# A change to a kernel

A Trainium2 kernel in Tile for eight cores. Each change is traced through the code before it is run; then its result is given, and at the end why.

## The inputs

From the reference program:

~~~python
kernel_name = 'mk_seq_preln_d1_jaxref_r4_d73c2d'
_drawn_inputs = setup_float32
def setup_float32(seed: int=0):
    np.random.seed(seed)
    _w = jnp.asarray
    def _L0_attn_setup():
        import jax, jax.numpy as jnp
        import numpy as np
        D_MODEL = 256
        NUM_HEADS = 16
        B, S = (1, 1024)
        key = jax.random.key(0)
        kx, kq, kk, kv, ko = jax.random.split(key, 5)
        std = (1.0 / D_MODEL) ** 0.5
        def trunc(k):
            return std * jax.random.truncated_normal(k, -3.0, 3.0, (D_MODEL, D_MODEL), dtype=jnp.float32)
        return {'x': jax.random.normal(kx, (B, S, D_MODEL), dtype=jnp.float32), 'W_Q': trunc(kq), 'W_K': trunc(kk), 'W_V': trunc(kv), 'W_O': trunc(ko)}
    _L0_attn_in = _L0_attn_setup()
    def _L0_ffn_setup():
        import jax, jax.numpy as jnp
        import numpy as np
        HIDDEN = 256
        MOE_FF = 128
        SHARED_FF = 704
        NUM_EXPERTS = 16
        TOP_K = 2
        NORM_TOPK = True
        key = jax.random.key(0)
        ks = jax.random.split(key, 8)
        s = 0.02
        return {'layer_input': jax.random.normal(ks[0], (1, 512, HIDDEN), dtype=jnp.float32), 'gate_w': jax.random.normal(ks[1], (NUM_EXPERTS, HIDDEN), dtype=jnp.float32) * s, 'w_gate_up': jax.random.normal(ks[2], (NUM_EXPERTS, HIDDEN, 2 * MOE_FF), dtype=jnp.float32) * s, 'w_down': jax.random.normal(ks[3], (NUM_EXPERTS, MOE_FF, HIDDEN), dtype=jnp.float32) * s, 'shared_w_gate': jax.random.normal(ks[4], (SHARED_FF, HIDDEN), dtype=jnp.float32) * s, 'shared_w_up': jax.random.normal(ks[5], (SHARED_FF, HIDDEN), dtype=jnp.float32) * s, 'shared_w_down': jax.random.normal(ks[6], (HIDDEN, SHARED_FF), dtype=jnp.float32) * s, 'shared_gate_w': jax.random.normal(ks[7], (1, HIDDEN), dtype=jnp.float32) * s}
    _L0_ffn_in = _L0_ffn_setup()
    _d = {'L0_attn_x': _L0_attn_in['x'], 'L0_attn_W_Q': _L0_attn_in['W_Q'], 'L0_attn_W_K': _L0_attn_in['W_K'], 'L0_attn_W_V': _L0_attn_in['W_V'], 'L0_attn_W_O': _L0_attn_in['W_O'], 'L0_ffn_gate_w': _L0_ffn_in['gate_w'], 'L0_ffn_w_gate_up': _L0_ffn_in['w_gate_up'], 'L0_ffn_w_down': _L0_ffn_in['w_down'], 'L0_ffn_shared_w_gate': _L0_ffn_in['shared_w_gate'], 'L0_ffn_shared_w_up': _L0_ffn_in['shared_w_up'], 'L0_ffn_shared_w_down': _L0_ffn_in['shared_w_down'], 'L0_ffn_shared_gate_w': _L0_ffn_in['shared_gate_w']}
    _x0 = _d['L0_attn_x']
    _d['L0_attn_x'] = jax.random.normal(jax.random.fold_in(jax.random.key(0), 1), (8, 512, 256), dtype=_x0.dtype)
    del _x0
    return _d
def setup_float32(seed=0):
    import zlib
    import numpy as np
    out = dict(_drawn_inputs(seed))
    spreads = {}
    factors = {'L0_ffn_gate_w': 7.261,
     'L0_ffn_w_gate_up': 6.734,
     'L0_ffn_w_down': 6.73,
     'L0_ffn_shared_w_gate': 4.117,
     'L0_ffn_shared_w_up': 4.06,
     'L0_ffn_shared_w_down': 4.078,
     'L0_ffn_shared_gate_w': 8.0}
    for name, (base, spread) in spreads.items():
        noise = np.random.default_rng([zlib.crc32(name.encode()), seed]).standard_normal(out[name].shape)
        drawn = base * np.exp(spread * noise) if base else spread * noise
        out[name] = jnp.asarray(drawn.astype(out[name].dtype))
    for name, factor in factors.items():
        out[name] = (out[name] * factor).astype(out[name].dtype)
    return out
def setup_inputs():
    return {k: jnp.asarray(v).astype(jnp.bfloat16) for k, v in setup_float32(0).items()}
~~~

## The kernel

This version passes the check below.

~~~python
from contextlib import ExitStack
import concourse.bass as bass
import concourse.tile as tile
from concourse import mybir
from concourse.masks import make_identity
BF = mybir.dt.bfloat16
HF = mybir.dt.float16
F32 = mybir.dt.float32
ALU = mybir.AluOpType
ACT = mybir.ActivationFunctionType
P = 128
S = 512
D = 256
NT = 4
H = 16
E = 16
FF = 704
FB = 6
EPS = 1e-5
BIG = 3.0e38
SILU_FROM = 2
def input_shard_spec():
    return {"L0_attn_x": (("core_a", "core_b", "hbm"), None, None)}
class Kernel:
    def __init__(self, tc, ins, outs, ctx):
        self.tc, self.nc, self.ins, self.out = tc, tc.nc, ins, outs[0]
        self.pool = ctx.enter_context(tc.tile_pool(name="main", bufs=1))
        self.wk = ctx.enter_context(tc.tile_pool(name="work", bufs=2))
        self.dram = ctx.enter_context(tc.tile_pool(name="dram", bufs=1, space=bass.MemoryType.DRAM))
        self.ps = ctx.enter_context(tc.tile_pool(name="ps", bufs=1, space=bass.MemoryType.PSUM))
    def sb(self, shape, dt, name):
        return self.pool.tile(shape, dt, name=name)
    def gu(self, shape, dt):
        return self.ps.tile(shape, dt, name="gu", bufs=3)
    def load(self):
        nc, ins, sb = self.nc, self.ins, self.sb
        self.x = sb([P, NT, D], BF, "x")
        nc.sync.dma_start(out=self.x[:], in_=ins["L0_attn_x"][0].rearrange("(i p) d -> p i d", p=P))
        self.wraw = {}
        for k, eng in (("Q", nc.scalar), ("K", nc.scalar), ("V", nc.sync), ("O", nc.sync)):
            t = sb([P, 2, D], BF, "w" + k)
            eng.dma_start(out=t[:], in_=ins["L0_attn_W_" + k].rearrange("(t p) d -> p t d", p=P))
            self.wraw[k] = t
        self.sgr = sb([P, FB, D], BF, "sgr")
        self.sur = sb([P, FB, D], BF, "sur")
        for t, k in ((self.sgr, "L0_ffn_shared_w_gate"), (self.sur, "L0_ffn_shared_w_up")):
            nc.sync.dma_start(out=t[:, 0:5, :], in_=ins[k][0:640, :].rearrange("(t p) d -> p t d", p=P))
            nc.sync.dma_start(out=t[0:64, 5, :], in_=ins[k][640:FF, :])
        self.sdr = sb([P, 2, FF], BF, "sdr")
        nc.sync.dma_start(out=self.sdr[:], in_=ins["L0_ffn_shared_w_down"].rearrange("(t p) f -> p t f", p=P))
        self.gw = sb([32, D], BF, "gw")
        nc.vector.memset(self.gw[:], 0.0)
        nc.sync.dma_start(out=self.gw[0:E, :], in_=ins["L0_ffn_gate_w"][:, :])
        nc.sync.dma_start(out=self.gw[E : E + 1, :], in_=ins["L0_ffn_shared_gate_w"][:, :])
        self.wgu = sb([P, E, 2, 256], BF, "wgu")
        self.wdn = sb([P, E, D], BF, "wdn")
        for q in range(4):
            for e in range(4 * q, 4 * q + 4, 2):
                nc.sync.dma_start(
                    out=self.wgu[:, e : e + 2],
                    in_=ins["L0_ffn_w_gate_up"][e : e + 2].rearrange("e (k p) f -> p e k f", p=P),
                )
            nc.sync.dma_start(
                out=self.wdn[:, 4 * q : 4 * q + 4],
                in_=ins["L0_ffn_w_down"][4 * q : 4 * q + 4].rearrange("e f d -> f e d"),
            )
    def constants(self):
        nc, sb = self.nc, self.sb
        self.ident = sb([P, P], BF, "ident")
        make_identity(nc, self.ident[:])
        self.idh = sb([P, P], HF, "idh")
        nc.vector.tensor_copy(self.idh[:], self.ident[:])
        self.mhalf = sb([P, NT], F32, "mhalf")
        nc.vector.memset(self.mhalf[:], -0.5)
        self.wqT = sb([P, 2, H, 32], BF, "wqT")
        self.wkT = sb([P, 2, H, 32], BF, "wkT")
        nc.vector.memset(self.wqT[:], 0.0)
        nc.vector.memset(self.wkT[:], 0.0)
        self.vaug = sb([P, NT, H, 17], HF, "vaug")
        nc.vector.memset(self.vaug[:, :, :, 16:17], 1.0)
        self.causal = sb([P, P], BF, "causal")
        nc.gpsimd.memset(self.causal[:], 1.0)
        nc.gpsimd.affine_select(
            out=self.causal[:], in_=self.causal[:], pattern=[[1, P]],
            compare_op=ALU.is_ge, fill=0.0, base=0, channel_multiplier=-1,
        )
        self.sgT = sb([P, 2, FB * P], BF, "sgT")
        self.suT = sb([P, 2, FB * P], BF, "suT")
        self.sdT = sb([P, FB, D], BF, "sdT")
        for t in (self.sgT, self.suT):
            nc.gpsimd.memset(t[:, :, FF:], 0.0)
        nc.gpsimd.memset(self.sdT[64:P, FB - 1, :], 0.0)
        self.rep = [sb([P, 8], F32, f"rep{p}") for p in range(NT)]
        for p in range(NT):
            nc.gpsimd.memset(self.rep[p][:], BIG)
    def stats(self, x, n, tag):
        nc = self.nc
        st = self.wk.tile([P, n, 6], F32, name=tag + "st")
        mv = self.wk.tile([P, n, 2], F32, name=tag + "mv")
        rs = self.wk.tile([P, n], F32, name=tag + "rs")
        for i in range(n):
            nc.vector.bn_stats(out=st[:, i, :], in_=x[:, i, :])
        for i in range(n):
            nc.vector.bn_aggr(out=mv[:, i, :], in_=st[:, i, :])
        nc.vector.tensor_scalar(out=rs[:], in0=mv[:, :, 1], scalar1=EPS, scalar2=None, op0=ALU.add)
        nc.gpsimd.tensor_tensor(out=rs[:], in0=rs[:], in1=self.mhalf[:, 0:n], op=ALU.pow)
        return mv, rs
    def transposes(self, pt, pieces, ident=None):
        ident = ident or self.ident
        for i, src in pieces:
            r, c = src.shape
            self.nc.tensor.transpose(pt[0:c, i, 0:r], src, ident[0:r, 0:r])
    def qkv(self):
        nc, sb, ps = self.nc, self.sb, self.ps
        stat = [None] * NT
        for lo, hi in ((0, 1), (1, NT)):
            mv, rs = self.stats(self.x[:, lo:hi], hi - lo, f"ln1{lo}")
            for i in range(lo, hi):
                stat[i] = (mv[:, i - lo, 0:1], rs[:, i - lo : i - lo + 1])
        xn = sb([P, NT, D], HF, "xn")
        for k, dst in (("Q", self.wqT), ("K", self.wkT)):
            w = self.wraw[k]
            pt = self.gu([P, 8, P], BF)
            self.transposes(pt, [(2 * dk + o, w[:, o, dk * P : (dk + 1) * P]) for dk in range(2) for o in range(2)])
            for dk in range(2):
                nc.scalar.copy(
                    dst[:, dk, :, 0:16], pt[:, 2 * dk : 2 * dk + 2, :].rearrange("p t (h e) -> p (t h) e", e=16)
                )
        wvT = sb([P, 2, D], BF, "wvT")
        self.woT = sb([P, 2, D], BF, "woT")
        for k, dst in (("V", wvT), ("O", self.woT)):
            w = self.wraw[k]
            pt = self.gu([P, 8, P], BF)
            self.transposes(pt, [(2 * dk + o, w[:, o, dk * P : (dk + 1) * P]) for dk in range(2) for o in range(2)])
            nc.scalar.copy(dst[:].rearrange("p a b -> p (a b)"), pt[:, 0:4, :].rearrange("p a b -> p (a b)"))
        self.qT = [sb([P, 4, P], HF, f"qT{t}") for t in range(NT)]
        self.kT = [sb([P, 4, P], HF, f"kT{t}") for t in range(NT)]
        for t in range(NT):
            nc.vector.tensor_scalar(
                out=xn[:, t, :], in0=self.x[:, t, :], scalar1=stat[t][0], scalar2=stat[t][1],
                op0=ALU.subtract, op1=ALU.mult,
            )
            pt = self.gu([P, 8, P], HF)
            self.transposes(pt, [(dk, xn[:, t, dk * P : (dk + 1) * P]) for dk in range(2)], self.idh)
            xnT = self.wk.tile([P, 2, P], HF, name="xnT", bufs=4)
            nc.vector.tensor_copy(xnT[:], pt[:, 0:2, :])
            for wT, dst in ((self.wqT, self.qT), (self.wkT, self.kT)):
                pm = ps.tile([P, 4, P], F32, name="sc", bufs=3)
                for g in range(4):
                    for dk in range(2):
                        nc.tensor.matmul(
                            pm[:, g, :], lhsT=wT[:, dk, 4 * g : 4 * g + 4, :].rearrange("p h e -> p (h e)"),
                            rhs=xnT[:, dk, :], start=dk == 0, stop=dk == 1,
                        )
                if dst is self.qT:
                    nc.scalar.copy(dst[t][:], pm[:])
                else:
                    nc.vector.tensor_copy(dst[t][:], pm[:])
            pm = self.gu([P, S], F32)
            for dk in range(2):
                nc.tensor.matmul(
                    pm[:, 0:D], lhsT=xnT[:, dk, :], rhs=wvT[:, dk, :], start=dk == 0, stop=dk == 1,
                )
            nc.scalar.copy(self.vaug[:, t, :, 0:16], pm[:, 0:D].rearrange("p (h e) -> p h e", e=16))
            yield
    def ffn_weights(self):
        nc, sb = self.nc, self.sb
        self.gwT = sb([P, 2, 32], BF, "gwT")
        pt = self.gu([P, 8, P], BF)
        self.transposes(pt, [(dk, self.gw[:, dk * P : (dk + 1) * P]) for dk in range(2)])
        nc.vector.tensor_copy(self.gwT[:], pt[:, 0:2, 0:32])
        yield
        for src, dst in ((self.sgr, self.sgT), (self.sur, self.suT)):
            for dk in range(2):
                pt = self.gu([P, 8, P], BF)
                self.transposes(
                    pt, [(f, src[0 : P if f < 5 else 64, f, dk * P : (dk + 1) * P]) for f in range(FB)]
                )
                nc.vector.tensor_copy(dst[:, dk, 0:FF], pt[:].rearrange("p a b -> p (a b)")[:, 0:FF])
                yield
        for f0 in (0, 3):
            pt = self.gu([P, 8, P], BF)
            self.transposes(
                pt,
                [
                    ((f - f0) * 2 + t, self.sdr[:, t, f * P : f * P + (P if f < 5 else 64)])
                    for f in range(f0, f0 + 3) for t in range(2)
                ],
            )
            n = 3 if f0 == 0 else 2
            nc.vector.tensor_copy(
                self.sdT[:, f0 : f0 + n, :].rearrange("p f d -> p (f d)"),
                pt[:, 0 : 2 * n, :].rearrange("p a b -> p (a b)"),
            )
            if f0:
                nc.vector.tensor_copy(self.sdT[0:64, 5, :], pt[0:64, 4:6, :].rearrange("p a b -> p (a b)"))
            yield
    def attention(self, p):
        nc = self.nc
        py = self.ps.tile([P, H, 17], F32, name="py")
        self.py[p] = py
        nb = p + 1
        gs = {1: 4, 2: 2, 3: 1, 4: 1}[nb]
        first = True
        for u in range(4 // gs):
            for jp in (0, 2):
                scs = [self.ps.tile([P, gs, nb, P], F32, name="sc", bufs=3) for _ in range(2)]
                for gi in range(gs):
                    g = u * gs + gi
                    for kt in range(nb):
                        for j in (jp, jp + 1):
                            r = slice(32 * j, 32 * j + 32)
                            nc.tensor.matmul(
                                scs[j - jp][:, gi, kt, :], lhsT=self.kT[kt][r, g, :], rhs=self.qT[p][r, g, :],
                                start=True, stop=True,
                            )
                prs = []
                for j in (jp, jp + 1):
                    pr = self.wk.tile([P, gs, nb, P], BF, name="pr", bufs=6)
                    nc.scalar.activation(out=pr[:], in_=scs[j - jp][:], func=ACT.Exp, scale=0.25)
                    nc.vector.tensor_tensor(
                        out=pr[:, :, p, :], in0=pr[:, :, p, :],
                        in1=self.causal[:].unsqueeze(1).to_broadcast([P, gs, P]), op=ALU.mult,
                    )
                    prs.append(pr)
                yield
                for j in (jp, jp + 1):
                    for gi in range(gs):
                        g = u * gs + gi
                        for kt in range(nb):
                            nc.tensor.matmul(
                                py[:, 4 * g + j, :], lhsT=prs[j - jp][:, gi, kt, :],
                                rhs=self.vaug[:, kt, 4 * g + j, :],
                                start=first, stop=kt == nb - 1, skip_group_check=True,
                            )
                            first = False
                yield
    def chain(self, p):
        nc, wk = self.nc, self.wk
        py = self.py[p]
        rd = wk.tile([P, H], F32, name="rd")
        nc.vector.reciprocal(out=rd[:], in_=py[:, :, 16])
        yn = wk.tile([P, H, 16], HF, name="yn")
        nc.vector.tensor_tensor(
            out=yn[:], in0=py[:, :, 0:16], in1=rd[:].unsqueeze(2).to_broadcast([P, H, 16]), op=ALU.mult
        )
        yf = yn[:].rearrange("p h e -> p (h e)")
        pt = self.gu([P, 4, P], HF)
        self.transposes(pt, [(dk, yf[:, dk * P : (dk + 1) * P]) for dk in range(2)], self.idh)
        yT = wk.tile([P, 2, P], HF, name="yT")
        nc.vector.tensor_copy(yT[:], pt[:, 0:2, :])
        yield
        po = self.gu([P, D], F32)
        for g in range(2):
            nc.tensor.matmul(po[:], lhsT=yT[:, g, :], rhs=self.woT[:, g, :], start=g == 0, stop=g == 1)
        x1 = self.sb([P, 1, D], F32, f"x1_{p}")
        nc.vector.tensor_tensor(out=x1[:, 0, :], in0=po[:], in1=self.x[:, p, :], op=ALU.add)
        mv, rs = self.stats(x1, 1, "ln2")
        yield
        xh = wk.tile([P, D], HF, name="xh")
        nc.vector.tensor_scalar(
            out=xh[:], in0=x1[:, 0, :], scalar1=mv[:, 0, 0:1], scalar2=rs[:, 0:1], op0=ALU.subtract, op1=ALU.mult
        )
        pt = self.gu([P, 4, P], HF)
        self.transposes(pt, [(dk, xh[:, dk * P : (dk + 1) * P]) for dk in range(2)], self.idh)
        xT = self.sb([P, 2, P], HF, f"xT_{p}")
        nc.vector.tensor_copy(xT[:], pt[:, 0:2, :])
        yield
        pl = self.gu([P, 32], F32)
        for i in range(2):
            nc.tensor.matmul(pl[:], lhsT=xT[:, i, :], rhs=self.gwT[:, i, :], start=i == 0, stop=i == 1)
        lg = wk.tile([P, 32], F32, name="lg")
        nc.vector.tensor_copy(lg[:], pl[:])
        top = wk.tile([P, 8], F32, name="top")
        mr = wk.tile([P, E], F32, name="mr")
        th = wk.tile([P, 2], F32, name="th")
        tn = wk.tile([P, 1], F32, name="tn")
        w2 = self.sb([P, 2], F32, f"w2_{p}")
        f = 0.5 if p < SILU_FROM else 1.0
        nc.vector.max(out=top[:], in_=lg[:, 0:E])
        nc.vector.tensor_tensor(out=lg[:, E + 1 : E + 2], in0=top[:, 1:2], in1=top[:, 0:1], op=ALU.subtract)
        nc.scalar.activation(out=th[:], in_=lg[:, E : E + 2], func=ACT.Tanh, scale=0.5)
        nc.vector.tensor_copy(self.rep[p][:, 0:2], top[:, 0:2])
        nc.vector.match_replace(out=mr[:], in_to_replace=self.rep[p][:], in_values=lg[:, 0:E], imm_value=-BIG)
        nc.vector.tensor_scalar(
            out=w2[:], in0=th[:], scalar1=0.5 * f, scalar2=0.5 * f, op0=ALU.mult, op1=ALU.add
        )
        nc.vector.tensor_scalar(out=tn[:], in0=th[:, 1:2], scalar1=-f, scalar2=None, op0=ALU.mult)
        nc.vector.tensor_scalar(
            out=mr[:], in0=mr[:], scalar1=-BIG, scalar2=w2[:, 1:2], op0=ALU.is_equal, op1=ALU.mult
        )
        m1 = wk.tile([P, E], F32, name="m1")
        nc.vector.tensor_scalar(
            out=m1[:], in0=lg[:, 0:E], scalar1=top[:, 0:1], scalar2=tn[:, 0:1], op0=ALU.is_equal, op1=ALU.mult
        )
        cb = wk.tile([P, E], BF, name="cb")
        nc.vector.tensor_tensor(out=cb[:], in0=mr[:], in1=m1[:], op=ALU.add)
        cB = self.sb([P, E, P], BF, f"cB_{p}")
        self.st[p] = (x1, xT, w2, cB)
        yield
        if p == 0:
            for e in range(0, E, 4):
                pb = self.gu([P, 4, P], F32)
                for i in range(4):
                    nc.tensor.matmul(
                        pb[:, i, :], lhsT=cb[:, e + i : e + i + 1].to_broadcast([P, P]), rhs=self.ident[:],
                        start=True, stop=True,
                    )
                nc.scalar.copy(cB[:, e : e + 4, :], pb[:])
            return
        pc = self.gu([P, 4, P], BF)
        self.transposes(pc, [(0, cb[:])])
        cT = wk.tile([E, P], BF, name="cT")
        nc.vector.tensor_copy(cT[:], pc[0:E, 0, :])
        cd = self.dram.tile([E, P], BF, name=f"cd_{p}")
        nc.sync.dma_start(out=cd[:], in_=cT[:])
        nc.sync.dma_start(out=cB[:], in_=cd[:].partition_broadcast(P))
    def ffn(self, p):
        nc, wk = self.nc, self.wk
        x1, xT, w2, cB = self.st[p]
        units = [("s", f) for f in range(0, FB, 2)] + [("e", e) for e in range(0, E, 2)]
        for kind, b in units:
            gu = self.gu([P, 2, 2, P], F32)
            for i in range(2):
                for gi in range(2):
                    for dk in range(2):
                        if kind == "s":
                            w = (self.sgT, self.suT)[gi][:, dk, (b + i) * P : (b + i + 1) * P]
                        else:
                            w = self.wgu[:, b + i, dk, gi * P : (gi + 1) * P]
                        nc.tensor.matmul(
                            gu[:, gi, i, :], lhsT=w, rhs=xT[:, dk, :], start=dk == 0, stop=dk == 1
                        )
            h = wk.tile([P, 2, P], BF, name="h", bufs=4)
            if p < SILU_FROM:
                t = wk.tile([P, 2, P], HF, name="t", bufs=4)
                gg = wk.tile([P, 2, P], BF, name="gg", bufs=4)
                nc.scalar.activation(out=t[:], in_=gu[:, 0], func=ACT.Tanh, scale=0.5)
                nc.vector.tensor_copy(gg[:], gu[:, 1])
                nc.vector.tensor_tensor(out=gg[:], in0=gg[:], in1=gu[:, 0], op=ALU.mult)
                nc.vector.scalar_tensor_tensor(
                    out=h[:], in0=t[:], scalar=1.0, in1=gg[:], op0=ALU.add, op1=ALU.mult
                )
                if kind == "e":
                    h2 = wk.tile([P, 2, P], BF, name="h2", bufs=4)
                    nc.gpsimd.tensor_tensor(out=h2[:], in0=h[:], in1=cB[:, b : b + 2, :], op=ALU.mult)
                    h = h2
            else:
                t = wk.tile([P, 2, P], BF, name="s", bufs=4)
                nc.scalar.activation(out=t[:], in_=gu[:, 0], func=ACT.Silu)
                if kind == "e":
                    cu = wk.tile([P, 2, P], BF, name="cu", bufs=4)
                    nc.vector.tensor_tensor(out=cu[:], in0=gu[:, 1], in1=cB[:, b : b + 2, :], op=ALU.mult)
                    nc.gpsimd.tensor_tensor(out=h[:], in0=t[:], in1=cu[:], op=ALU.mult)
                else:
                    nc.vector.tensor_tensor(out=h[:], in0=gu[:, 1], in1=t[:], op=ALU.mult)
            if b == 0:
                acc = self.ps.tile([P, D], F32, name="acc", bufs=1)
            n = FB if kind == "s" else E
            for i in range(2):
                wd = self.sdT[:, b + i, :] if kind == "s" else self.wdn[:, b + i, :]
                nc.tensor.matmul(
                    acc[:], lhsT=h[:, i, :], rhs=wd, start=b + i == 0, stop=b + i == n - 1,
                )
            if kind == "s" and b + 2 == FB:
                r = wk.tile([P, D], F32, name="r")
                nc.vector.scalar_tensor_tensor(
                    out=r[:], in0=acc[:], scalar=w2[:, 0:1], in1=x1[:, 0, :], op0=ALU.mult, op1=ALU.add
                )
            yield
        ob = self.sb([P, D], BF, f"ob_{p}")
        self.ob[p] = ob
        nc.vector.tensor_tensor(out=ob[:], in0=acc[:], in1=r[:], op=ALU.add)
def run(*gens):
    lists = [(g, n) for g, n in gens]
    total = max(n for _, n in lists)
    done = [0] * len(lists)
    for step in range(total):
        for i, (g, n) in enumerate(lists):
            while done[i] < n and done[i] * total <= step * n:
                next(g, None)
                done[i] += 1
    for g, _ in lists:
        for _ in g:
            pass
def seq(*gens):
    for g in gens:
        yield from g()
def kernel(tc, ins, outs):
    nc = tc.nc
    with ExitStack() as ctx:
        k = Kernel(tc, ins, outs, ctx)
        k.py, k.st, k.ob = {}, {}, {}
        k.load()
        k.constants()
        every = [k.sb([P, 8, D], BF, f"every_{p}") for p in range(NT)]
        att = lambda p: (lambda: k.attention(p))
        chain = lambda p: (lambda: k.chain(p))
        ffn = lambda p: (lambda: k.ffn(p))
        qkv = k.qkv()
        next(qkv)
        run((k.attention(0), 4))
        next(qkv, None)
        run((seq(chain(0)), 5), (seq(att(1)), 8), (k.ffn_weights(), 7), (qkv, 3))
        with tc.collective(replica_groups=[list(range(8))], shared_outs=[e[:] for e in every], sems=NT) as cc:
            for p in range(NT):
                if p == 0:
                    run((ffn(0)(), 11), (seq(chain(1), att(2)), 5 + 16))
                elif p == 1:
                    run((ffn(1)(), 11), (seq(chain(2), att(3)), 5 + 16))
                elif p == 2:
                    run((ffn(2)(), 11), (seq(chain(3)), 5))
                else:
                    run((ffn(3)(), 11))
                inc = cc.remote_dma_broadcast_einops(
                    every[p][:], k.ob[p][:], remote_sem=cc.sems[p], repeat="R p f -> S p R f"
                )
                cc.wait_inc(cc.sems[p], inc, acquire=[every[p][:]])
                nc.sync.dma_start(
                    out=k.out[:, p * P : (p + 1) * P, :].rearrange("r p d -> p r d"), in_=every[p][:]
                )
~~~

## The check

Each version is built for the chip and then run in the instruction-level simulator with its race detector on. The run must end, and the outputs must be finite and agree with the reference within bounds. A version can fail by a data race, a semaphore race, a deadlock, NaN or inf, wrong values, a read of memory that it has not written, or a refusal by the build. The simulator fills memory that was never written with NaN and refuses most reads of bytes that still belong to an earlier tile. Tile gives a tile its slot at its first write; tiles of one tag take their slots in the order in which the code first writes them, while other ready work may be reordered; a deadlock over slots is found when the kernel is built.

## Change 1, to the kernel above

~~~diff
--- before.py
+++ after.py
@@ -64,6 +64,13 @@
                 out=self.wdn[:, 4 * q : 4 * q + 4],
                 in_=ins["L0_ffn_w_down"][4 * q : 4 * q + 4].rearrange("e f d -> f e d"),
             )
+    def warm(self, n):
+        nc = self.nc
+        z = self.sb([P, 256], BF, "warm")
+        nc.vector.memset(z[:], 0.0)
+        pm = self.ps.tile([P, D], F32, name="acc", bufs=1)
+        for _ in range(n):
+            nc.tensor.matmul(pm[:], lhsT=z[:, 0:P], rhs=z[:], start=True, stop=True)
     def constants(self):
         nc, sb = self.nc, self.sb
         self.ident = sb([P, P], BF, "ident")
@@ -332,28 +339,22 @@
                             gu[:, gi, i, :], lhsT=w, rhs=xT[:, dk, :], start=dk == 0, stop=dk == 1
                         )
             h = wk.tile([P, 2, P], BF, name="h", bufs=4)
+            t = wk.tile([P, 2, P], BF, name="t", bufs=4)
+            if kind == "e":
+                cu = wk.tile([P, 2, P], BF, name="cu", bufs=4)
+                nc.vector.tensor_tensor(out=cu[:], in0=gu[:, 1], in1=cB[:, b : b + 2, :], op=ALU.mult)
             if p < SILU_FROM:
-                t = wk.tile([P, 2, P], HF, name="t", bufs=4)
-                gg = wk.tile([P, 2, P], BF, name="gg", bufs=4)
-                nc.scalar.activation(out=t[:], in_=gu[:, 0], func=ACT.Tanh, scale=0.5)
-                nc.vector.tensor_copy(gg[:], gu[:, 1])
-                nc.vector.tensor_tensor(out=gg[:], in0=gg[:], in1=gu[:, 0], op=ALU.mult)
+                th = wk.tile([P, 2, P], HF, name="th", bufs=4)
+                nc.scalar.activation(out=th[:], in_=gu[:, 0], func=ACT.Tanh, scale=0.5)
                 nc.vector.scalar_tensor_tensor(
-                    out=h[:], in0=t[:], scalar=1.0, in1=gg[:], op0=ALU.add, op1=ALU.mult
-                )
-                if kind == "e":
-                    h2 = wk.tile([P, 2, P], BF, name="h2", bufs=4)
-                    nc.gpsimd.tensor_tensor(out=h2[:], in0=h[:], in1=cB[:, b : b + 2, :], op=ALU.mult)
-                    h = h2
+                    out=t[:], in0=th[:], scalar=1.0, in1=gu[:, 0], op0=ALU.add, op1=ALU.mult
+                )
             else:
-                t = wk.tile([P, 2, P], BF, name="s", bufs=4)
                 nc.scalar.activation(out=t[:], in_=gu[:, 0], func=ACT.Silu)
-                if kind == "e":
-                    cu = wk.tile([P, 2, P], BF, name="cu", bufs=4)
-                    nc.vector.tensor_tensor(out=cu[:], in0=gu[:, 1], in1=cB[:, b : b + 2, :], op=ALU.mult)
-                    nc.gpsimd.tensor_tensor(out=h[:], in0=t[:], in1=cu[:], op=ALU.mult)
-                else:
-                    nc.vector.tensor_tensor(out=h[:], in0=gu[:, 1], in1=t[:], op=ALU.mult)
+            if kind == "e":
+                nc.gpsimd.tensor_tensor(out=h[:], in0=t[:], in1=cu[:], op=ALU.mult)
+            else:
+                nc.vector.tensor_tensor(out=h[:], in0=gu[:, 1], in1=t[:], op=ALU.mult)
             if b == 0:
                 acc = self.ps.tile([P, D], F32, name="acc", bufs=1)
             n = FB if kind == "s" else E
@@ -391,6 +392,7 @@
     with ExitStack() as ctx:
         k = Kernel(tc, ins, outs, ctx)
         k.py, k.st, k.ob = {}, {}, {}
+        k.warm(26)
         k.load()
         k.constants()
         every = [k.sb([P, 8, D], BF, f"every_{p}") for p in range(NT)]
~~~

### Trace

1. The diff, hunk by hunk.
 - Hunk 1 adds `warm(n)`: SBUF tile "warm" [P, 256] BF, a VectorE memset, a PSUM tile of tag "acc" (bufs=1), and n matmuls into it.
 - Hunk 2 rewrites the body of `ffn`: tag "t" becomes BF for every p; "cu" is now used for every p when kind is "e"; the new tag "th" [P, 2, P] HF is made in pool `wk`, where `chain` already has `th` [P, 2] F32; tags "gg", "h2" and "s" go.
 - Hunk 3 calls `k.warm(26)` before `k.load()`.

2. PSUM banks. Before: "gu" 3, "sc" 3, "py" 1 (pool bufs=1), "acc" 1, eight in all. `warm` uses the tag "acc" with the same shape [P, D] F32, 1024 bytes, and bufs=1, so no ninth bank appears. The count stays at 8 × 2 KiB.

3. Operands of the warm matmul. `lhsT=z[:, 0:P]` is [128, 128] BF, `rhs=z[:]` is [128, 256] BF, and the output is [128, 256] F32 in one bank. K = 128 on both sides, and N = 256 ≤ 512. The memset writes all 256 columns before the first matmul reads; Tile orders that read after write. Each matmul has `start=True, stop=True`, so each overwrites with zeros and 26 in a row on the in-order TensorE give 0.0. No NaN arises.

4. Does the unread tile of `warm` release its slot? The next tile of tag "acc" is in `ffn(0)` at ("s", 0): `acc = self.ps.tile(...)`, first written by the matmul with `start=b + i == 0`. The release of a tile depends on all its accessors; here these are the 26 matmuls, which depend only on the memset. Nothing in `warm` waits for anything later, so the slot frees early. First-write order is also the code order: warm, then ffn(0)'s two accs, and so on. No cycle over "acc".

5. Does a stale bit from warm disturb acc? The first matmul of ("s", 0) has start true, which by the Trainium skill's page on PSUM clears the bank's bits over the written quadrants and overwrites. M = 128 covers all four quadrants. The shared accumulation ends at b+i = 5 and expert accumulation restarts with start at b+i = 0 in a new tile. Closed.

6. Tag "th" in `wk`. `chain` has `th = wk.tile([P, 2], F32, name="th")` with the pool default bufs=2; `ffn` has `wk.tile([P, 2, P], HF, name="th", bufs=4)`. Is a shared tag with two shapes, dtypes and bufs a fault? Tiles of one tag share slots sized to the largest tile: max(8, 512) bytes = 512. The differing shape and dtype are already exercised: "gu" carries BF, HF and F32 in various shapes. The differing bufs is new: 2 against 4. In the passing code every use of "gu", "sc", "t", "cu", "h", "pr" gives the same bufs each time. What the builder does with two values (the first, the larger, a refusal) is not in the printed lines. The tag is derived from `name` as far as "gu" and "sc" show, since they are meant to rotate three slots.

7. Suppose the tag is shared with some number of slots. Can "th" deadlock? First writes occur in code order, interleaved by `run`. Consider p = 0: `run((ffn(0)(), 11), (seq(chain(1), att(2)), 21))`. The `chain` th is written by the Tanh over `lg[:, E:E+2]` and read by `w2` and `tn`, all in one stretch with no yield between. The ffn th is written by Tanh on `gu[:, 0]` and read by `scalar_tensor_tensor` in the same stretch. Each tile's last reader comes before the next tile of the tag in program order, so even one slot suffices: every release depends only on earlier instructions. chain(0)'s th is written before any ffn one. With 2 or 4 slots no cycle appears.

8. Is the ffn th overwritten while chain's is live, by name? `th` is a Python local in separate methods; no attribute is shared. Tile orders reuse of a slot by release. chain's `th[:, 1:2]` is read for `tn` before the next "th" tile. Closed apart from the bufs question in step 6.

9. Arithmetic for p < 2. `t = (tanh(g/2) + 1) * g` = 2·silu(g). For "s": `h = gu[:, 1] * t` = 2·silu·u; the factor 0.5 sits in `w2[:, 0:1]`, from `f = 0.5 if p < SILU_FROM`: w2 = 0.5f·th + 0.5f = f·sigmoid. So 0.5·2 cancels. For "e": `cu = u * cB`, where cB carries f through `w2[:, 1:2]` and `tn`; `h = t * cu` = 2·silu·u·f·weight. The same product as before. For p ≥ 2: f = 1.0, t = Silu, and both branches match the old code. One rounding to BF of `t` and one of `cu` replace those of gg, h and h2; comparable error.

10. Operand legality. `cu`: VectorE, `in0=gu[:, 1]` PSUM F32 and cB SBUF BF: one PSUM input. `scalar_tensor_tensor`: th in SBUF and gu in PSUM: one PSUM input. `h` for "s": gu PSUM, t SBUF. GpSimd: t, cu, h all SBUF, so its ban on PSUM holds. Everything starts at partition 0, so no two inputs lie in different quadrants. Outputs are SBUF BF of [P, 2, P]; `cB[:, b:b+2, :]` with b = 14 ends at 16 = E.

11. cB availability: for p = 0 `cB` is written by four `nc.scalar.copy` groups after chain(0)'s last yield. `run` drains every generator before returning, so the tail is emitted before ffn(0). For p ≥ 1 the broadcast DMA is traced in the chain before ffn(p): chain(1) inside the p = 0 run, which also drains. The new `cu` read for p < 2 is of the same bytes as h2's old read and merely earlier in the unit. Written before read.

12. Slot order for h, t, cu (bufs=4). In each unit of kind "e" with p < 2 the first writes are cu (VectorE), th (ScalarE), t, h. t is first written by VectorE for p < 2 and by ScalarE for p ≥ 2; the last t of p = 1 (b = 14) is read by GpSimd and freed before reuse four units on. The readers of each are in the same unit. For kind "s" no cu is created, so no unwritten tile remains. `cu` read of gu and Tanh's read of gu share a bank on two engines: Tile serializes same-bank pairs, so no collision.

13. Space: "gg" (4×512), "h2" (4×512) and "s" (4×512) go, 6144 bytes; "warm" adds 512 and "th" grows by at most about 2048. SBUF shrinks.

14. Ordering of the acc matmul against the collective: `k.warm(26)` precedes the collective context and touches no semaphore of `cc`. `ob` still follows the expert acc. `r` reads the shared acc before the second acc reuses the one slot, as its last reader is in the same unit. No new wait.

15. Weighing. The riskiest new access is the shared tag "th" with bufs 2 and 4; its use closes under any slot count because each tile's readers precede the next first write, and only an unseen builder check on bufs could refuse it. The PSUM reuse by `warm` closes on `start=b + i == 0`. The forecast is a pass.

Verdict before the run: it passes the check (chance of passing: 82 in 100).

### Result

The version was refused by the build.

~~~text
AssertionError: In a pool, same tags must have the same bufs, align_bytes and offset, but bufs 4 != 2 or align_bytes 32 != 32 or offset None != None for th
~~~

## Trying a fix

Step 6 found the shared tag and left its handling open. The message answers: for th, bufs 4 from the new tile in `ffn` differs from bufs 2, the default of `wk` that `chain` takes; align_bytes 32 and offset None agree. A repair can give the new tile its own tag.

~~~diff
--- before.py
+++ after.py
@@ -345,5 +345,5 @@
                 nc.vector.tensor_tensor(out=cu[:], in0=gu[:, 1], in1=cB[:, b : b + 2, :], op=ALU.mult)
             if p < SILU_FROM:
-                th = wk.tile([P, 2, P], HF, name="th", bufs=4)
+                th = wk.tile([P, 2, P], HF, name="tg", bufs=4)
                 nc.scalar.activation(out=th[:], in_=gu[:, 0], func=ACT.Tanh, scale=0.5)
                 nc.vector.scalar_tensor_tensor(
~~~

The name "tg" occurs nowhere else in `wk`, so "th" keeps bufs 2 and "tg" has bufs 4 at its only call. The cost is four slots of 512 bytes per partition, less than the 6144 bytes that "gg", "h2" and "s" gave up. The remaining risk is a second fault behind the refusal: the `warm` tile in "acc", whose tag has bufs=1 at both places, or the rounding of `t` and `cu` to BF. Both look closed. Chance of passing: 90 in 100.

The patched version passed the check.

The run confirms that the refusal is gone and that the whole change, with `warm(26)` and the new `ffn` body, passes the check; the patched version was not run on a chip. The new tag cures the fault without adding order or giving up a part of the change. It leaves "th" with 2 slots for `chain` and gives "tg" 4 in `ffn`. No run tested a hunk alone.

## Why change 1 failed

The rule is that within a pool, tiles of one tag must agree in `bufs`, `align_bytes` and offset; the build's message states it. With no `tag=` argument and offset None, as here, the tag is the tile's name.

Before the change, "th" was written at one place in `wk`, in `chain`, so no second count could meet it. The build refuses the failing version, so no program of it exists.

The trace in hindsight. Step 6 found the exact pair and wrote "The differing bufs is new: 2 against 4", then left the result to what "is not in the printed lines". Step 15 set the refusal aside as something "only an unseen builder check on bufs could" cause and forecast a pass. The printed code pointed the other way: each tag made at several places, such as "sc" with `bufs=3` or, in the failing version, "acc" with `bufs=1`, repeats one count. Tiles of one tag share one set of `bufs` slots, so two counts leave that set undefined.

Step 7 answered a different question, whether any slot count deadlocks, and could not close this one.

Step 9 miscounts the roundings to BF for p < 2. For "e" those of `t`, `cu` and `h` replace two of `gg`, one of `h` and one of `h2`; for "s" those of `t` and `h` replace two of `gg` and one of `h`. The new form rounds less often, and the patched version keeps it, so this had no part in the failure.

To carry over. When a change adds a tile to a pool, look for its tag, which is its name where no `tag=` is written and its offset is None, among all tiles of that pool, in other methods too. Compare `bufs`, counting the pool default where none is written, and `align_bytes` and offset as well. A differing count under one tag is refused by the build even where any slot count would run without a deadlock.
